# A change to a kernel

A Trainium2 kernel in raw Bass. Each change is traced through the code before it is run; then its result is given, and at the end why.

## The inputs

From the reference program:

~~~python
kernel_name = 'mk_flamingo_gated_d1_seqx_r4_3ad631'
~~~

The reference program's inputs, by name, type and shape:

~~~text
x: float32 [8, 512, 256]
ctx_1024: float32 [8, 1024, 256]
g_xattn: float32 [1]
g_ffn: float32 [1]
L0_xattn_Wq1: float32 [256, 256]
L0_xattn_Wk1: float32 [256, 256]
L0_xattn_Wv1: float32 [256, 256]
L0_xattn_Wq2: float32 [256, 256]
L0_xattn_Wk2: float32 [256, 256]
L0_xattn_Wv2: float32 [256, 256]
L0_xattn_fc1_w: float32 [256, 256]
L0_xattn_fc1_b: float32 [256]
L0_xattn_fc2_w: float32 [256, 256]
L0_xattn_fc2_b: float32 [256]
L0_xattn_ln1_g: float32 [256]
L0_xattn_ln1_b: float32 [256]
L0_xattn_ln2_g: float32 [256]
L0_xattn_ln2_b: float32 [256]
L0_xattn_ln3_g: float32 [256]
L0_xattn_ln3_b: float32 [256]
L0_ffn_Wr: float32 [256, 8]
L0_ffn_W1: float32 [8, 256, 1024]
L0_ffn_b1: float32 [8, 1024]
L0_ffn_W2: float32 [8, 1024, 256]
L0_ffn_b2: float32 [8, 256]
~~~

## The kernel

This version passes the check below. Parts that the changes do not touch are left out, as marked.

~~~python
from contextlib import ExitStack
import concourse.bass as bass
from concourse import mybir
F32 = mybir.dt.float32
F16 = mybir.dt.float16
I32 = mybir.dt.int32
U32 = mybir.dt.uint32
ALU = mybir.AluOpType
ACT = mybir.ActivationFunctionType
AX = mybir.AxisListType
P = 128
EPS = 1e-5
MASKED = -3.0e38
# ... lines 14 to 27 stand in the diff
EMPTIED = {
# ... lines 29 to 56 stand in the diff
    def __init__(self, j, offset):
        self.j, self.offset = j, offset
    def times(self, n, plus):
        at = n * self.offset + plus
        return at if self.j is None else self.j * n + at
def flamingo_moe_kernel(nc, x, ctx_in, g_x, g_f, wq1, wk1, wv1, wq2, wk2, wv2, fc1_w, fc1_b, fc2_w, fc2_b,
                        ln1_g, ln1_b, ln2_g, ln2_b, ln3_g, ln3_b, wr, w1, b1, w2, b2, out, xs):
    B, S, D = x.shape
    SK = ctx_in.shape[1]
    E, _, F = w1.shape
    DC, QT, KT = D // P, S // P, SK // P
    FC = F // P
    T = B * S
    CAP = int(T * 1.25 / E)
    SLOTS = 2 * CAP
    ROW = xs.shape[1]
# ... lines 73 to 79 stand in the diff
    with ctx:
        def sb(name, shape, dt=F32):
            return ctx.enter_context(nc.sbuf_tensor(name, shape, dt))
# ... lines 83 to 91 left out
        W_IN = 32
        def load_expert(eng, e):
            eng.dma_start(w1_raw, w1[e].rearrange("(c p) f -> p c f", p=P)).then_inc(w_in, 16)
            eng.dma_start(w2_raw, w2[e].rearrange("(c p) d -> p c d", p=P)).then_inc(w_in, 16)
        attention(nc, locals())
        experts(nc, locals())
def mm3(pe, out, left, right, first=True, last=True):
    (lh, ll), (rh, rl) = left, right
    pe.matmul(out, lh, rh, start=first, stop=False)
    pe.matmul(out, lh, rl, start=False, stop=False)
    return pe.matmul(out, ll, rh, start=False, stop=last)
def attention(nc, g):
# ... lines 104 to 107 left out
    B, S, D, SK, E, F, DC, QT, KT, FC, T, CAP, SLOTS, ROW, TOKEN, WEIGHT, SCALE, SELF_W = (g[n] for n in (
# ... lines 109 to 111 left out
    with ExitStack() as ctx:
        def sb(name, shape, dt=F32):
            return ctx.enter_context(nc.sbuf_tensor(name, shape, dt))
# ... lines 115 to 123 left out
        key2 = sb("key2", [P, SK])
        iota_e = sb("iota_e", [P, E])
# ... lines 126 to 131 stand in the diff
        wr_sb = sb("wr_sb", [P, DC, E])
        a1 = pair("a1", [P, DC, D])
        a2 = pair("a2", [P, DC, D])
        wv1_p, wv2_p = pair("wv1", [P, DC, D]), pair("wv2", [P, DC, D])
        fc1_p, fc2_p = pair("fc1", [P, DC, D]), pair("fc2", [P, DC, D])
        b1_raw = sb("b1_raw", [E * FC + DC, P])
        gates_in = sb("gates_in", [P, 2])
        x_sb = sb("x_sb", [P, QT, D])
        xn = sb("xn", [P, QT, D])
# ... lines 141 to 147 left out
        y1 = sb("y1", [P, QT, D])
        x2 = sb("x2", [P, QT, D])
        x2T = pair("x2T", [P, DC, S])
        c_sb = sb("c_sb", [P, KT, D])
        c_p = pair("c", [P, KT, D])
# ... lines 153 to 156 left out
        p2T = pair("p2T", [P, KT, S])
        c2T = pair("c2T", [P, DC, S])
        x3 = sb("x3", [P, QT, D])
        xr = sb("xr", [P, QT, D])
        x3b = sb("x3b", [P, QT, D])
        x3T = pair("x3T", [P, DC, S])
        fh = sb("fh", [P, DC, S])
        fh_p = pair("fh", [P, DC, S])
        x4 = sb("x4", [P, QT, D])
        x4T = sb("x4T", [P, DC, S])
        rows = sb("rows", [P, QT, ROW])
# ... lines 168 to 173 stand in the diff
        top = [sb(f"top{n}", [P, QT]) for n in range(2)]
        ntop = [sb(f"ntop{n}", [P, QT]) for n in range(2)]
# ... lines 176 to 194 left out
        newly = sb("newly", [P, 2 * E])
        raw_w = {n: sm2[:, i // 2, (i % 2) * DC * D:(i % 2 + 1) * DC * D].rearrange("p (c d) -> p c d", c=DC)
# ... lines 197 to 203 stand in the diff
        banks = {"T": pool_t, "M": pool_m, "S": pool_s}
        ev = {n: sem(n) for n in SIGNALS}
        setup_in, vec_in, const_p, const_v = sem("setup_in"), sem("vec_in"), sem("const_p"), sem("const_v")
        wT_p, wT_v, a_p, a_v, gates = sem("wT_p"), sem("wT_v"), sem("a_p"), sem("a_v"), sem("gates")
        blank_out, settled = sem("blank_out"), sem("settled")
# ... lines 209 to 211 left out
        def done(name, ins):
            ins.then_inc(ev[name], unit(name))
        def need(eng, name, it, k=None):
            n, k = SIGNALS[name], SIGNALS[name] - 1 if k is None else k
            eng.wait_ge(ev[name], it.times(n * unit(name), 1 + (k + 1) * unit(name)))
        def before(eng, name, it):
            eng.wait_ge(ev[name], it.times(SIGNALS[name] * unit(name), 1))
        def live(i, step):
            return 0 <= i - LAG[step[0]] < B
        def fills_in(pool, i):
            return [(s, k) for s in ORDER if live(i, s) for k in range(FILLS[pool].get(s, 0))]
        def fill(pool, step, k, i):
            index = fills_in(pool, i).index((step, k))
            assert len(fills_in(pool, i)) % 2 == 0
            return index
        def bank_of(pool, step, k, at):
            return banks[pool][fill(pool, step, k, at[0]) % 2]
        def open_fill(pe, pool, step, k, at):
            i, j = at
# ... lines 231 to 241 stand in the diff
            else:
                number = numbers[was[1]]
            need(pe, event, Iteration(j, i - back - LAG[was[0][0]]), number)
            return banks[pool][index % 2]
        def walk(eng, body):
            def one(i, j):
# ... lines 248 to 258 stand in the diff
                if n != "dispatched":
                    eng.sem_inc(ev[n], 1)
        def settle(eng):
            eng.sem_inc(settled, 1)
# ... lines 263 to 271 left out
        def _(sp):
# ... lines 273 to 277 left out
            sp.dma_start(b1_raw[0:E * FC, :], b1.rearrange("e (c p) -> (e c) p", p=P)).then_inc(vec_in, 16)
            sp.dma_start(b1_raw[E * FC:, :], fc1_b.rearrange("(c p) -> c p", p=P)).then_inc(vec_in, 16)
            sp.dma_start(wr_sb[:], wr.rearrange("(c p) e -> p c e", p=P)).then_inc(vec_in, 16)
            for v, n in ((ln1_g, "g1"), (ln1_b, "o1"), (ln2_g, "g2"), (ln2_b, "o2"), (ln3_g, "g3"), (ln3_b, "o3"),
                         (fc2_b, "fc2_b")):
                sp.dma_start(vec[n][:], v.partition_broadcast(P)).then_inc(vec_in, 16)
# ... lines 284 to 290 stand in the diff
                    before(sp, "ctx_l", it)
                    before(sp, "ctxT_p", it)
                    done("ctx_in", sp.dma_start(c_sb[:], batch(ctx_in, it)))
# ... lines 294 to 300 stand in the diff
            sp.wait_ge(ev["x4_out"], 1 + 16 * B)
            g["load_expert"](sp, 0)
        @block.gpsimd
        def _(pool):
            credit(pool, names[4:20])
# ... lines 306 to 314 stand in the diff
                pool.iota(key1[:, q_seg[t]:q_seg[t] + P * (t + 1)], [[1, P * (t + 1)]], base=0, channel_multiplier=0,
                          allow_small_or_imprecise_dtypes=True).then_inc(const_p, 1)
            pool.iota(key2[:], [[1, SK]], base=0, channel_multiplier=0,
                      allow_small_or_imprecise_dtypes=True).then_inc(const_p, 1)
            pool.iota(iota_e[:], [[1, E]], base=0, channel_multiplier=0,
                      allow_small_or_imprecise_dtypes=True).then_inc(const_p, 1)
            pool.iota(slot_off[:], [[0, QT], [CAP, 2]], base=-1, channel_multiplier=0,
                      allow_small_or_imprecise_dtypes=True).then_inc(const_p, 1)
            pool.iota(token[:], [[P, QT]], base=0, channel_multiplier=1,
                      allow_small_or_imprecise_dtypes=True).then_inc(const_p, 1)
            pool.wait_ge(const_p, 12 + QT)
            pool.affine_select(out=ident[:], in_=ident[:], compare_op=ALU.not_equal, fill=1.0, base=0,
                               pattern=[[-1, P]], channel_multiplier=1).then_inc(const_p, 1)
            pool.affine_select(out=tri[:], in_=tri[:], compare_op=ALU.is_ge, fill=0.0, base=0,
                               pattern=[[1, P]], channel_multiplier=-1).then_inc(const_p, 1)
            for t in range(QT):
                d = key1[:, q_seg[t] + P * t:q_seg[t] + P * (t + 1)]
                pool.affine_select(out=d, in_=d, compare_op=ALU.is_ge, fill=NEVER, base=0, pattern=[[-1, P]],
                                   channel_multiplier=1).then_inc(const_p, 1)
            pool.iota(blank[:, TOKEN:TOKEN + 1].bitcast(I32), [[0, 1]], base=T, channel_multiplier=1).then_inc(const_p, 1)
            pool.wait_ge(const_p, 15 + 2 * QT)
            pool.dma_start(xs.rearrange("(c p) d -> p c d", p=P),
                           blank.unsqueeze(1).to_broadcast([P, E * SLOTS // P, ROW])).then_inc(blank_out, 16)
            pool.dma_start(out[T:T + P, :], blank[:, 0:D]).then_inc(blank_out, 16)
            pool.wait_ge(gates, 1)
            pool.wait_ge(vec_in, 16 * 12)
# ... lines 341 to 352 stand in the diff
                of = vec[offset][:].unsqueeze(1).to_broadcast([P, QT, D])
                done(scaled, pool.tensor_tensor(src[:], src[:], sc, ALU.mult))
                need(pool, scaled, it)
                done(ready, pool.tensor_tensor(dst[:], src[:], of, ALU.add))
            def step(s, it, at):
                if s == "b_ctx":
# ... lines 359 to 361 left out
                    done("ctx_l", pool.tensor_tensor(c_p[1][:], c_sb[:], c_p[0][:], ALU.subtract))
                if s == "c_x3T":
                    need(pool, "x3", it)
# ... lines 365 to 372 stand in the diff
                if s == "c_fc1":
                    for c in range(DC):
                        need(pool, "fh_h", it, c)
                        if c == 0:
# ... lines 377 to 394 stand in the diff
                    for t in range(QT):
                        for k in range(2):
                            n = 2 * t + k
# ... lines 398 to 407 stand in the diff
            pe.wait_ge(const_p, 13 + QT)
            pe.wait_ge(setup_in, 16 * 8)
            for i, n in enumerate(("wq1", "wk1", "wq2", "wk2")):
                if i >= 2:
                    pe.wait_ge(wT_v, i - 1)
                for eb in range(DC):
# ... lines 414 to 418 left out
            nb = E * FC + DC
            pe.transpose(pool_m[0][:, 0:nb], b1_raw[:], ident[0:nb, 0:nb]).then_inc(wT_p, 1)
# ... lines 421 to 430 left out
            def part(p, *i):
                return p[0][i], p[1][i]
            def turn(src, c, tiles, pool, step, k, at):
                bank = open_fill(pe, pool, step, k, at)
                for n, t in enumerate(tiles):
                    m = pe.transpose(bank[:, n * P:(n + 1) * P], src[:, t, c * P:(c + 1) * P], ident[:])
                return m
# ... lines 438 to 465 left out
            def step(s, it, at):
# ... lines 467 to 516 left out
                if s == "b_p2T":
                    need(pe, "p2", it)
                    for k in range(KT):
                        bank = open_fill(pe, "T", s, k, at)
                        for t in range(QT):
                            m = pe.transpose(bank[:, t * P:(t + 1) * P], sm2[:, t, k * P:(k + 1) * P], ident[:])
                        done("p2T_p", m)
                if s == "c_x4T":
# ... lines 525 to 540 stand in the diff
                    for t in range(QT):
                        for d in range(DC):
                            m = pe.matmul(bank[:, t * E:(t + 1) * E], x4T[:, d, t * P:(t + 1) * P], wr_sb[:, d, :],
                                          start=d == 0, stop=d == DC - 1)
                    done("logits_p", m)
                if s == "a_p1T":
                    need(pe, "p1", it)
                    for k in range(QT):
                        bank = open_fill(pe, "T", s, k, at)
# ... lines 550 to 587 left out
        EVACUATE = {
            "b_ctx": ("T", "ctxT_p", ctxT, "ctxT_h", "ctxT_l", "s2_p"),
            "c_x3T": ("T", "x3T_p", x3T, "x3T_h", "x3T_l", "fc1_p"),
            "b_q2T": ("M", "q2T_p", q2T, "q2T_h", "q2T_l", "s2_p"),
# ... lines 592 to 619 stand in the diff
                        done(high, act.activation(dst, bank_of(pool, s, k, at)[:, 0:w], ACT.Copy))
                if s == "b_ctx":
# ... lines 622 to 628 stand in the diff
                if s == "c_fc1":
                    for c in range(DC):
                        need(act, "fc1_p", it, c)
# ... lines 632 to 637 stand in the diff
                    for t in (b0, b0 + 1):
                        done("p2", act.activation(sm2[:, t, :], sm2[:, t, :], ACT.Exp, bias=ntop[1][:, t:t + 1],
                                                  scale=SCALE, accum_out=total[1][:, t:t + 1]))
                if s == "a_s1":
                    need(act, "nmax1", it)
                    for t in range(QT):
                        o, w = q_seg[t], P * (t + 1)
                        done("p1", act.activation(sm1[:, o:o + w], sm1[:, o:o + w], ACT.Exp,
                                                  bias=ntop[0][:, t:t + 1], scale=SCALE,
# ... lines 647 to 657 left out
        def _(dve):
# ... lines 659 to 663 left out
            dve.tensor_copy(b1T[:], pool_m[0][:, 0:E * FC + DC]).then_inc(wT_v, 1)
            for n, p in (("wv1", wv1_p), ("wv2", wv2_p), ("fc1", fc1_p), ("fc2", fc2_p)):
                ins = dve.tensor_copy(p[0][:], raw_w[n])
            ins.then_inc(const_v, 1)
            dve.wait_ge(const_v, 1)
            for n, p in (("wv1", wv1_p), ("wv2", wv2_p), ("fc1", fc1_p), ("fc2", fc2_p)):
                ins = dve.tensor_tensor(p[1][:], raw_w[n], p[0][:], ALU.subtract)
            ins.then_inc(const_v, 1)
            for i, p in enumerate((a1, a2)):
                dve.wait_ge(a_p, i + 1)
                src = pool_s[i][:, 0:DC * D].rearrange("p (c d) -> p c d", c=DC)
                dve.tensor_copy(p[0][:], src).then_inc(const_v, 1)
                dve.wait_ge(const_v, 3 + i)
                dve.tensor_tensor(p[1][:], src, p[0][:], ALU.subtract).then_inc(a_v, 1)
            dve.wait_ge(const_p, 17 + 2 * QT)
            def norm_stats(n, it, src, width):
                for t in range(QT):
                    done(f"bn{n}", dve.bn_stats(stat[n][:, t, :], src[:, t, 0:width]))
                need(dve, f"bn{n}", it)
                settle(dve)
# ... lines 684 to 695 stand in the diff
                need(dve, e, it)
                ins = dve.tensor_scalar(nz_k[n][:], bank_of("M", s, 0, at)[:, 0:tiles], 0.0, None, ALU.not_equal)
                done(nz, ins)
                need(dve, lp, it)
                ins = dve.tensor_reduce(length[n][:], bank_of("M", s, 1, at)[:, 0:tiles], AX.X, ALU.add)
# ... lines 701 to 711 left out
                need(dve, name, it, 2)
            def step(s, it, at):
# ... lines 714 to 734 stand in the diff
                    count(0, QT, s, at, it, SELF_W, key1, mask1)
                if s in ("b_s2a", "b_s2b"):
                    b0 = 0 if s == "b_s2a" else 2
# ... lines 738 to 744 left out
                        ins = dve.tensor_tensor_reduce(sm2[:, t, :], bank_of("S", s, n, at)[:], mask2[:], 1.0,
                                                       -3.4e38, ALU.add, ALU.max, top[1][:, t:t + 1])
# ... lines 747 to 764 left out
                if s == "c_fc2":
                    need(dve, "x3b", it)
                    before(dve, "x4_out", it)
                    for h in range(2):
                        need(dve, "fc2_p", it, h)
# ... lines 770 to 792 stand in the diff
                        o = (t % 2) * D
# ... lines 794 to 807 stand in the diff
                    need(dve, "route", it, r[0])
                    r[0] += 1
                if s == "c_logits":
                    need(dve, "logits_p", it)
                    ins = dve.tensor_copy(lg[:], bank_of("M", s, 0, at)[:, 0:QT * E].rearrange(
# ... lines 813 to 858 left out
def experts(nc, g):
    (w1, w2, b2, out, xs, ident, b1T, w_in, w1_raw, w2_raw) = (g[n] for n in (
        "w1", "w2", "b2", "out", "xs", "ident", "b1T", "w_in", "w1_raw", "w2_raw"))
    D, E, F, DC, FC, T, SLOTS, ROW, TOKEN, WEIGHT, CAP, W_IN = (g[n] for n in (
        "D", "E", "F", "DC", "FC", "T", "SLOTS", "ROW", "TOKEN", "WEIGHT", "CAP", "W_IN"))
    CH = 2 * P
    NCH = SLOTS // CH
    PAIR = 2 * NCH
    HF = FC // 2
    assert SLOTS % CH == 0 and E % 2 == 0
    with ExitStack() as ctx:
        def sb(name, shape, dt=F32):
            return ctx.enter_context(nc.sbuf_tensor(name, shape, dt))
# ... lines 872 to 879 left out
        xT_p = [[sb(f"sxT_{n}{h}", [P, DC, CH], F16) for h in "hl"] for n in range(2)]
# ... lines 881 to 885 left out
        bias = [sb(f"bias{n}", [P, FC]) for n in range(2)]
        zero1 = sb("zero1", [P, 1], I32)
        bank_x = [psum(f"bank_x{n}", [P, DC, CH]) for n in range(2)]
        bank_h = [psum(f"bank_h{n}", [P, 2, CH]) for n in range(4)]
        bank_y = [psum(f"bank_y{n}", [P, 2, D]) for n in range(2)]
        N = {"w_h": 4, "w_l": 4, "b2_in0": 1, "b2_in1": 1, "slot_in0": NCH, "slot_in1": NCH, "xT_f": PAIR, "xT_h": PAIR, "xT_l": PAIR,
# ... lines 892 to 894 left out
        ev = {n: sem("e_" + n) for n in N}
# ... lines 896 to 898 left out
        def done(n, ins):
            ins.then_inc(ev[n], unit(n))
        CREDIT = 64
        def upto(eng, n, j, k):
            eng.wait_ge(ev[n], j * (N[n] * unit(n)) + (CREDIT + k * unit(n)))
        def credit(eng, names):
            for n in names:
                if n != "added":
                    eng.sem_inc(ev[n], CREDIT)
# ... lines 908 to 913 left out
            def two_experts(j, last):
                for h in range(2):
                    upto(sp, "y_b", j, 2 * NCH * (h - 1))
                    done(f"b2_in{h}", sp.dma_start(b2_bc[h][:], b2[j * 2 + h].partition_broadcast(P)))
                    for c in range(NCH):
                        n = h * NCH + c
                        upto(sp, "y_w", j, 2 * n - 2)
                        upto(sp, "dest", j, 2 * n - 2)
                        done(f"slot_in{n % 2}", sp.dma_start(slot_x[n % 2][:], xs_v[j * PAIR + n]))
                        if c == 1 and not (last and h == 1):
                            upto(sp, "w_l", j, 2 * h + 2)
                            g["load_expert"](sp, j * 2 + (h + 1))
# ... lines 926 to 929 left out
        def _(pool):
# ... lines 931 to 939 left out
            def two_experts(j, last):
                for n in range(PAIR):
                    for t in range(2):
                        k = 2 * n + t
                        upto(pool, f"slot_in{n % 2}", j, n // 2 + 1)
                        upto(pool, "y_w", j, k + 1)
                        done("dest", pool.tensor_tensor(
                            dest[t][:], slot_x[n % 2][:, t, TOKEN:TOKEN + 1].bitcast(I32), zero1[:], ALU.add))
                        upto(pool, "dest", j, k + 1)
                        pool.sem_inc(zeroed, 1)
                        done("added", pool.indirect_dma_start(
                            out, bass.IndirectOffsetOnAxis(ap=dest[t][:].bitcast(U32), axis=0), ys[t][:], None,
                            compute_op=ALU.add, oob_is_err=True))
                        if n % NCH == 2 and t == 0 and not (last and n > NCH):
                            split_low(j, n // NCH + 1)
                        pool.wait_ge(ev["added"], j * (16 * 2 * PAIR) + 16 * (k + 1))
                        pool.sem_inc(ev["ys_free"], 1)
# ... lines 957 to 961 left out
        def _(pe):
            credit(pe, names[8:12])
            def turn(j, n):
                upto(pe, f"slot_in{n % 2}", j, n // 2 + 1)
                upto(pe, "xT_l", j, n - 1)
                for d in range(DC):
                    for t in range(2):
# ... lines 969 to 978 stand in the diff
                    for b in range(HF):
                        k = n * HF + b
                        upto(pe, "hid_l", j, k - 3)
                        bank = bank_h[k % 4]
                        for f2 in range(2):
                            f = 2 * b + f2
                            for d in range(DC):
                                fs = slice(f * P, (f + 1) * P)
# ... lines 987 to 992 stand in the diff
                            if t == 0 and f % 2 == 0:
                                upto(pe, "hid_l", j, n * HF + f // 2 + 1)
                            ts = slice(t * P, (t + 1) * P)
                            m = mm3(pe, bank_y[n % 2][:, t, :],
# ... lines 997 to 1002 stand in the diff
            def split_high(j, h):
                act.wait_ge(w_in, j * (2 * W_IN) + W_IN * (h + 1))
                upto(act, "y_f", j, NCH * (h - 1))
                done("w_h", act.activation(w1_p[h % 2][0][:], w1_raw, ACT.Copy))
                done("w_h", act.activation(w2_p[h % 2][0][:], w2_raw, ACT.Copy))
                done("bias", act.activation(bias[h % 2][:], b1T[:, bass.ds((j * 2 + h) * FC, FC)], ACT.Copy))
            def two_experts(j, last):
                for n in range(PAIR):
# ... lines 1011 to 1019 stand in the diff
                        upto(act, "hid_l", j, k - 1)
                        for f2 in range(2):
                            f = 2 * b + f2
# ... lines 1023 to 1043 stand in the diff
                        if b == 0:
                            upto(dve, "y_f", j, n - 1)
                        fs = slice(2 * b, 2 * b + 2)
                        done("hid_h", dve.tensor_copy(hid_p[n % 2][0][:, fs, :], hid[b % 2][:]))
# ... lines 1048 to 1053 stand in the diff
                    for t in range(2):
                        k = 2 * n + t
                        done("y_b", dve.tensor_tensor(yb[t][:], bank_y[n % 2][:, t, :], b2_bc[h][:], ALU.add))
                        upto(dve, "y_b", j, k + 1)
                        upto(dve, "ys_free", j, k - 1)
                        choice = (n % NCH * 2 + t) // (CAP // P)
# ... lines 1060 to 1065 stand in the diff
        'L0_ffn_Wr', 'L0_ffn_W1', 'L0_ffn_b1', 'L0_ffn_W2', 'L0_ffn_b2']
def kernel(**inputs):
# ... lines 1068 to 1081 left out
    xs = nc.dram_tensor("slot_rows", (slots, d + 4), _mybir.dt.float32, kind="Internal").ap()
# ... lines 1083 to 1085 left out
~~~

## The check

Each version is built for the chip and then run in the instruction-level simulator with its race detector on. The run must end, and the outputs must be finite and agree with the reference within bounds. A version can fail by a data race, a semaphore race, a deadlock, NaN or inf, wrong values, a read of memory that it has not written, or a refusal by the build. The simulator fills memory that was never written with NaN and refuses most reads of bytes that still belong to an earlier tile. The race detector takes semaphore waits and drains, with what follows from them, as order. Queue order serves between TensorE's matmuls and transposes, except in the row-tile case below; on another engine it does not order a compute instruction's write after an earlier compute instruction's read, whatever the distance. It also counts as data races, when nothing orders them, two engines on one PSUM bank and 32-partition quadrant, reads included; two matmuls from different row tiles of one tiling mode into one bank and quadrant; and two Pool instructions in which different Q7 cores both read or both write the same 16 partitions, the cores being counted from each operand's start partition. A wait on an engine's compute instruction covers its earlier compute instructions. Most reads of SBUF or PSUM bytes last written under another tensor's name are refused, padding included.

## Change 1, to the kernel above

~~~diff
--- before.py
+++ after.py
@@ -14,14 +14,15 @@
 NEVER = 1.0e9
 SKIP = 30000.0
 ORDER = [
-    "b_ctx", "c_x3T", "b_q2T", "a_ln0", "c_fc1", "b_len", "a_xnT", "b_s2a", "c_fc2", "b_s2b", "c_ln3",
-    "a_q1T", "a_len", "a_s1", "b_p2T", "c_x4T", "b_c2T", "c_logits", "a_p1T", "c_rank", "a_c1T", "b_z2",
-    "b_ln2", "a_z1", "c_slots", "a_ln1", "a_x2T", "c_gone",
+    "b_q2T", "b_ctx", "a_xnT", "b_len", "a_q1T", "b_s2a", "d_send", "c_x3T", "a_len", "b_s2b", "c_fc1",
+    "a_s1", "c_fc2", "a_p1T", "c_n3", "a_c1T", "b_p2T", "c_x4", "a_z1", "c_n4", "a_n1", "b_c2T0", "b_c2T1",
+    "c_x4T", "b_z2", "a_x2T", "z_ln0", "c_logits", "b_n2", "z_n0", "c_rank", "c_slots",
 ]
-LAG = {"a": 0, "b": 1, "c": 2}
+LAG = {"z": 0, "a": 1, "b": 2, "c": 3, "d": 4}
+DEPTH = max(LAG.values())
 FILLS = {
     "T": {"b_ctx": 4, "c_x3T": 2, "a_xnT": 2, "b_p2T": 8, "c_x4T": 2, "a_p1T": 4, "a_x2T": 2},
-    "M": {"b_q2T": 2, "c_fc1": 2, "b_len": 2, "c_fc2": 2, "a_q1T": 2, "a_len": 2, "b_c2T": 2,
+    "M": {"b_q2T": 2, "c_fc1": 2, "b_len": 2, "c_fc2": 2, "a_q1T": 2, "a_len": 2, "b_c2T0": 1, "b_c2T1": 1,
           "c_logits": 1, "a_c1T": 2, "c_rank": 1, "b_z2": 2, "a_z1": 2},
     "S": {"b_s2a": 2, "b_s2b": 2, "a_s1": 2},
 }
@@ -29,28 +30,29 @@
     "b_ctx": ("ctxT_l", range(4)), "c_x3T": ("x3T_l", range(2)), "a_xnT": ("xnT_l", range(2)),
     "b_p2T": ("p2T_l", range(8)), "c_x4T": ("x4T", range(2)), "a_p1T": ("p1T_l", range(4)),
     "a_x2T": ("x2T_l", range(2)), "b_q2T": ("q2T_l", range(2)), "c_fc1": ("fh", range(2)),
-    "c_fc2": ("y3", range(2)), "a_q1T": ("q1T_l", range(2)), "b_c2T": ("c2T_l", range(2)),
+    "c_fc2": ("y3", range(2)), "a_q1T": ("q1T_l", range(2)), "b_c2T0": ("c2T_l", [0]),
+    "b_c2T1": ("c2T_l", [1]),
     "c_logits": ("logits", [0]), "a_c1T": ("c1T_l", range(2)), "c_rank": ("route", [6]),
     "b_z2": ("y2", [1, 3]), "a_z1": ("y1", [1, 3]), "b_s2a": ("sm2", [0, 1]), "b_s2b": ("sm2", [2, 3]),
     "a_s1": ("sm1", [2, 3]), "b_len": (("nz2", "len2"), None), "a_len": (("nz1", "len1"), None),
 }
 SIGNALS = {
     "x_in": 1, "ctx_in": 1, "xr_in": 1, "x4_out": 1, "dispatched": 8,
-    "bn0": 4, "mv0": 1, "ve0": 1, "rstd0": 1, "xn": 1, "xn_h": 1, "xn_l": 1,
+    "bn0": 4, "mv0": 1, "ve0": 1, "rstd0": 1, "nm0": 1, "nb0": 1, "xn": 1, "xn_h": 1, "xn_l": 1,
     "xnT_p": 2, "xnT_h": 2, "xnT_l": 2, "q1T_p": 2, "q1T_h": 2, "q1T_l": 2,
     "e1_p": 1, "nz1": 1, "len1_p": 1, "len1": 1, "mask1": 1, "inv1": 3,
     "s1_p": 2, "sm1": 4, "nmax1": 1, "p1": 4, "p1T_p": 4, "p1T_h": 4, "p1T_l": 4,
     "c1T_p": 2, "c1T_h": 2, "c1T_l": 2, "z1_p": 2, "y1": 4,
-    "bn1": 4, "mv1": 1, "ve1": 1, "rstd1": 1, "yn1": 1, "yg1": 1, "x2": 1,
+    "bn1": 4, "mv1": 1, "ve1": 1, "rstd1": 1, "nm1": 1, "nb1": 1, "yn1": 1, "yg1": 1, "x2": 1,
     "x2T_p": 2, "x2T_h": 2, "x2T_l": 2,
     "ctx_h": 1, "ctx_l": 1, "ctxT_p": 4, "ctxT_h": 4, "ctxT_l": 4,
     "q2T_p": 2, "q2T_h": 2, "q2T_l": 2, "e2_p": 1, "nz2": 1, "len2_p": 1, "len2": 1, "mask2": 1,
     "inv2": 3, "s2_p": 4, "sm2": 4, "nmax2": 2, "p2": 4, "p2T_p": 8, "p2T_h": 8, "p2T_l": 8,
     "c2T_p": 2, "c2T_h": 2, "c2T_l": 2, "z2_p": 2, "y2": 4,
-    "bn2": 4, "mv2": 1, "ve2": 1, "rstd2": 1, "yn2": 1, "yg2": 1, "x3": 1,
+    "bn2": 4, "mv2": 1, "ve2": 1, "rstd2": 1, "nm2": 1, "nb2": 1, "yn2": 1, "yg2": 1, "x3": 1,
     "x3b": 1, "x3T_p": 2, "x3T_h": 2, "x3T_l": 2, "fc1_p": 2, "fh": 2, "fh_h": 2, "fh_l": 2,
-    "fc2_p": 2, "y3": 2, "bn3": 4, "mv3": 1, "ve3": 1, "rstd3": 1, "yn3": 1, "yg3": 1, "yb3": 1, "x4": 1,
-    "bn4": 4, "mv4": 1, "ve4": 1, "rstd4": 1, "rowx": 1, "x4T_p": 2, "x4T": 2,
+    "fc2_p": 2, "y3": 2, "bn3": 4, "mv3": 1, "ve3": 1, "rstd3": 1, "nm3": 1, "nb3": 1, "yn3": 1, "yg3": 1, "xro": 1, "x4": 1,
+    "bn4": 4, "mv4": 1, "ve4": 1, "rstd4": 1, "nm4": 1, "nb4": 1, "rowx": 1, "x4T_p": 2, "x4T": 2,
     "logits_p": 1, "logits": 1, "route": 12, "gap": 1, "gate": 1, "rank_p": 1, "slots": 1, "rows_gone": 1,
 }
 class Iteration:
@@ -73,7 +75,7 @@
     TOKEN, WEIGHT = D, D + 1
     SCALE = 1.0 / 4.0
     SELF_W = P * QT * (QT + 1) // 2
-    assert D == 256 and S == 512 and SK == 1024 and E == 8 and CAP % P == 0 and B > 2
+    assert D == 256 and S == 512 and SK == 1024 and E == 8 and CAP % P == 0 and B > DEPTH
     q_seg = [P * t * (t + 1) // 2 for t in range(QT)]
     k_seg = [P * (t * QT - t * (t - 1) // 2) for t in range(QT)]
     ctx = ExitStack()
@@ -126,6 +128,7 @@
         slot_off = sb("slot_off", [P, QT, 2])
         neg_half = sb("neg_half", [P, QT])
         eps = sb("eps", [P, QT])
+        neg_one = sb("neg_one", [P, QT])
         token = sb("token", [P, QT])
         taken = sb("taken", [P, 2 * E], F16)
         vec = {n: sb(n + "_bc", [P, D]) for n in ("g1", "o1", "g2", "o2", "g3", "o3", "fc2_b")}
@@ -168,6 +171,8 @@
         stat = [sb(f"stat{n}", [P, QT, 6]) for n in range(5)]
         mv = [sb(f"mv{n}", [P, QT, 2]) for n in range(5)]
         ve = [sb(f"ve{n}", [P, QT]) for n in range(5)]
+        nm = [sb(f"nm{n}", [P, QT]) for n in range(5)]
+        nb = [sb(f"nb{n}", [P, QT]) for n in range(5)]
         rstd = [sb(f"rstd{n}", [P, QT]) for n in range(5)]
         nz_k = [sb("nz_k1", [P, QT], F16), sb("nz_k2", [P, KT], F16)]
         length = [sb(f"length{n}", [P, 1]) for n in range(2)]
@@ -197,7 +202,7 @@
                  for i, n in enumerate(("wq1", "wk1", "wq2", "wk2", "wv1", "wv2", "fc1", "fc2"))}
         wT = {n: t[:, :, 0:D] for n, t in (("wq1", fh), ("wk1", x4T))}
         wT["wq2"], wT["wk2"] = fh[:, :, D:2 * D], x4T[:, :, D:2 * D]
-        blank = x3[:, 0:2, :].rearrange("p t d -> p (t d)")[:, 0:ROW]
+        blank = rows[:, 0, :]
         pool_t = [psum(f"bank_t{n}", [P, 512]) for n in range(2)]
         pool_m = [psum(f"bank_m{n}", [P, 512]) for n in range(2)]
         pool_s = [psum(f"bank_s{n}", [P, 1024]) for n in range(2)]
@@ -231,11 +236,12 @@
             index = fill(pool, step, k, i)
             if index >= 2:
                 was, back = fills_in(pool, i)[index - 2], 0
-            elif i > 0:
-                was, back = fills_in(pool, i - 1)[index - 2], 1
-                assert j is None or was == fills_in(pool, i)[index - 2]
             else:
-                return banks[pool][index % 2]
+                back = next((n for n in range(1, i + 1) if fills_in(pool, i - n)), None)
+                if back is None:
+                    return banks[pool][index % 2]
+                was = fills_in(pool, i - back)[index - 2]
+                assert j is None or (back == 1 and was == fills_in(pool, i)[index - 2])
             event, numbers = EMPTIED[was[0]]
             if was[0] == "b_len" or was[0] == "a_len":
                 event, number = event[was[1]], 0
@@ -248,11 +254,11 @@
                 for s in ORDER:
                     if live(i, s):
                         body(s, Iteration(j, i - LAG[s[0]]), (i, j))
-            for i in (0, 1):
+            for i in range(DEPTH):
                 one(i, None)
-            with eng.Fori(0, B - 2) as j:
-                one(2, j)
-            for i in (B, B + 1):
+            with eng.Fori(0, B - DEPTH) as j:
+                one(DEPTH, j)
+            for i in range(B, B + DEPTH):
                 one(i, None)
         def credit(eng, names):
             for n in names:
@@ -284,7 +290,7 @@
             sp.dma_start(gates_in[:, 0:1], g_x.partition_broadcast(P)).then_inc(vec_in, 16)
             sp.dma_start(gates_in[:, 1:2], g_f.partition_broadcast(P)).then_inc(vec_in, 16)
             def step(s, it, at):
-                if s == "a_ln0":
+                if s == "z_ln0":
                     before(sp, "xn", it)
                     done("x_in", sp.dma_start(x_sb[:], batch(x, it)))
                 if s == "b_ctx":
@@ -294,7 +300,7 @@
                 if s == "c_x3T":
                     before(sp, "x4", it)
                     done("xr_in", sp.dma_start(xr[:], batch(x, it)))
-                if s == "c_ln3":
+                if s == "c_x4":
                     need(sp, "x4", it)
                     done("x4_out", sp.dma_start(out_rows(it), x4[:]))
             walk(sp, step)
@@ -306,9 +312,9 @@
             pool.memset(ident[:], 0.0).then_inc(const_p, 1)
             pool.memset(tri[:], 1.0).then_inc(const_p, 1)
             pool.memset(ones[:], 1.0).then_inc(const_p, 1)
-            pool.memset(blank, 0.0).then_inc(const_p, 1)
             pool.memset(neg_half[:], -0.5).then_inc(const_p, 1)
             pool.memset(eps[:], EPS).then_inc(const_p, 1)
+            pool.memset(neg_one[:], -1.0).then_inc(const_p, 1)
             pool.memset(taken[:], 0.0).then_inc(const_p, 1)
             pool.memset(rows[:], 0.0).then_inc(const_p, 1)
             for t in range(QT):
@@ -341,12 +347,15 @@
             for n in ("g3", "o3"):
                 pool.tensor_scalar(vec[n][:], vec[n][:], tanh_g[:, 0:1], None, ALU.mult).then_inc(const_p, 1)
             pool.wait_ge(const_p, 17 + 2 * QT)
-            pool.wait_ge(blank_out, 32)
             def norm_rstd(n, it):
                 need(pool, f"mv{n}", it)
                 done(f"ve{n}", pool.tensor_tensor(ve[n][:], mv[n][:, :, 1], eps[:], ALU.add))
+                done(f"nm{n}", pool.tensor_tensor(nm[n][:], mv[n][:, :, 0], neg_one[:], ALU.mult))
                 need(pool, f"ve{n}", it)
                 done(f"rstd{n}", pool.tensor_tensor(rstd[n][:], ve[n][:], neg_half[:], ALU.pow))
+                need(pool, f"nm{n}", it)
+                need(pool, f"rstd{n}", it)
+                done(f"nb{n}", pool.tensor_tensor(nb[n][:], nm[n][:], rstd[n][:], ALU.mult))
             def affine(n, it, src, dst, scale, offset, scaled, ready):
                 need(pool, f"yn{n}", it)
                 sc = vec[scale][:].unsqueeze(1).to_broadcast([P, QT, D])
@@ -365,8 +374,9 @@
                     before(pool, "y3", it)
                     fb = vec["fc2_b"][:].unsqueeze(1).to_broadcast([P, QT, D])
                     done("x3b", pool.tensor_tensor(x3b[:], x3[:], fb, ALU.add))
-                if s == "a_ln0":
+                if s == "z_ln0":
                     norm_rstd(0, it)
+                if s == "z_n0":
                     need(pool, "xn_h", it)
                     before(pool, "c1T_p", it)
                     done("xn_l", pool.tensor_tensor(xn_p[1][:], xn[:], xn_p[0][:], ALU.subtract))
@@ -377,18 +387,28 @@
                             before(pool, "fc2_p", it)
                         done("fh_l", pool.tensor_tensor(fh_p[1][:, c, :], fh[:, c, :], fh_p[0][:, c, :],
                                                         ALU.subtract))
-                if s == "c_ln3":
+                    need(pool, "xr_in", it)
+                    before(pool, "x4", it)
+                    ob = vec["o3"][:].unsqueeze(1).to_broadcast([P, QT, D])
+                    done("xro", pool.tensor_tensor(xr[:], xr[:], ob, ALU.add))
+                if s == "c_fc2":
                     norm_rstd(3, it)
-                    affine(3, it, x4, x4, "g3", "o3", "yg3", "yb3")
+                if s == "c_n3":
+                    need(pool, "yn3", it)
+                    sc = vec["g3"][:].unsqueeze(1).to_broadcast([P, QT, D])
+                    done("yg3", pool.tensor_tensor(x4[:], x4[:], sc, ALU.mult))
+                if s == "c_x4":
                     norm_rstd(4, it)
-                if s == "b_ln2":
+                if s == "a_z1":
+                    norm_rstd(1, it)
+                if s == "a_n1":
+                    before(pool, "y2", it)
+                    affine(1, it, y1, x2, "g1", "o1", "yg1", "x2")
+                if s == "b_z2":
                     norm_rstd(2, it)
+                if s == "b_n2":
                     affine(2, it, x3, x3, "g2", "o2", "yg2", "x3")
-                if s == "a_ln1":
-                    norm_rstd(1, it)
-                    before(pool, "y2", Iteration(it.j, it.offset))
-                    affine(1, it, y1, x2, "g1", "o1", "yg1", "x2")
-                if s == "c_slots":
+                if s == "d_send":
                     need(pool, "slots", it)
                     need(pool, "rowx", it)
                     settle(pool)
@@ -398,10 +418,15 @@
                             done("dispatched", pool.indirect_dma_start(
                                 xs, bass.IndirectOffsetOnAxis(ap=slot[:, n:n + 1].bitcast(U32), axis=0),
                                 rows[:, t, :], None, bounds_check=E * SLOTS - 1, oob_is_err=False))
-                if s == "c_gone":
-                    pool.wait_ge(ev["dispatched"], it.times(16 * 2 * QT, 16 * 2 * QT))
+                if s == "c_n4":
+                    SENT = 16 * 2 * QT
+                    if it.j is not None or it.offset > 0:
+                        pool.wait_ge(ev["dispatched"], it.times(SENT, 0))
+                    else:
+                        pool.wait_ge(blank_out, 32)
                     pool.sem_inc(ev["rows_gone"], 1)
             walk(pool, step)
+            pool.wait_ge(ev["dispatched"], 16 * 2 * QT * B)
         @block.tensor
         def _(pe):
             credit(pe, names[20:40])
@@ -525,16 +550,16 @@
                     need(pe, "rowx", it)
                     for c in range(DC):
                         done("x4T_p", turn(rows, c, range(QT), "T", s, c, at))
-                if s == "b_c2T":
+                if s in ("b_c2T0", "b_c2T1"):
+                    c = int(s[-1])
                     need(pe, "ctx_l", it)
-                    for c in range(DC):
-                        bank = open_fill(pe, "M", s, c, at)
-                        for k in range(KT):
-                            if c == 0:
-                                need(pe, "p2T_l", it, k)
-                            m = mm3(pe, bank[:], part(c_p, slice(None), k, slice(c * P, (c + 1) * P)),
-                                    part(p2T, slice(None), k, slice(None)), k == 0, k == KT - 1)
-                        done("c2T_p", m)
+                    bank = open_fill(pe, "M", s, 0, at)
+                    for k in range(KT):
+                        if c == 0:
+                            need(pe, "p2T_l", it, k)
+                        m = mm3(pe, bank[:], part(c_p, slice(None), k, slice(c * P, (c + 1) * P)),
+                                part(p2T, slice(None), k, slice(None)), k == 0, k == KT - 1)
+                    done("c2T_p", m)
                 if s == "c_logits":
                     need(pe, "x4T", it)
                     bank = open_fill(pe, "M", s, 0, at)
@@ -592,28 +617,33 @@
             "a_xnT": ("T", "xnT_p", xnT, "xnT_h", "xnT_l", "s1_p"),
             "a_q1T": ("M", "q1T_p", q1T, "q1T_h", "q1T_l", "s1_p"),
             "b_p2T": ("T", "p2T_p", p2T, "p2T_h", "p2T_l", "c2T_p"),
-            "b_c2T": ("M", "c2T_p", c2T, "c2T_h", "c2T_l", "z2_p"),
+            "b_c2T0": ("M", "c2T_p", c2T, "c2T_h", "c2T_l", "z2_p"),
+            "b_c2T1": ("M", "c2T_p", c2T, "c2T_h", "c2T_l", "z2_p"),
             "a_p1T": ("T", "p1T_p", p1T, "p1T_h", "p1T_l", "c1T_p"),
             "a_c1T": ("M", "c1T_p", c1T, "c1T_h", "c1T_l", "z1_p"),
             "a_x2T": ("T", "x2T_p", x2T, "x2T_h", "x2T_l", "q2T_p"),
         }
+        def number(s, k):
+            return 1 if s == "b_c2T1" else k
         def where(s, k, t):
             if s == "b_ctx":
                 return t[:, k // 2, (k % 2) * 512:(k % 2 + 1) * 512], 512
             if s == "a_p1T":
                 w = P * (QT - k)
                 return t[:, k_seg[k]:k_seg[k] + w], w
-            return t[:, k, :], 512
+            return t[:, number(s, k), :], 512
         @block.scalar
         def _(act):
             credit(act, names[40:70])
             act.wait_ge(vec_in, 16 * 12)
             act.activation(tanh_g[:], gates_in[:], ACT.Tanh).then_inc(gates, 1)
+            NORMS = {"z_n0": (0, x_sb, xn, "xn"), "a_n1": (1, y1, y1, "yn1"), "b_n2": (2, x3, x3, "yn2"),
+                     "c_n3": (3, x4, x4, "yn3"), "c_n4": (4, x4, rows, "rowx")}
             def step(s, it, at):
                 if s in EVACUATE:
                     pool, filled, t, high, _, reader = EVACUATE[s]
                     for k in range(FILLS[pool][s]):
-                        need(act, filled, it, k)
+                        need(act, filled, it, number(s, k))
                         if k == 0:
                             before(act, reader, it)
                         dst, w = where(s, k, t[0])
@@ -622,7 +652,20 @@
                     need(act, "ctx_in", it)
                     before(act, "c2T_p", it)
                     done("ctx_h", act.activation(c_p[0][:], c_sb[:], ACT.Copy))
-                if s == "a_xnT":
+                for ln, (n, src, dst, ready) in NORMS.items():
+                    if s == ln:
+                        need(act, f"nb{n}", it)
+                        if n == 0:
+                            before(act, "y1", it)
+                            before(act, "xn_l", it)
+                            before(act, "xnT_p", it)
+                        if n == 4:
+                            need(act, "rows_gone", it)
+                        for t in range(QT):
+                            m = act.activation(dst[:, t, 0:D], src[:, t, :], ACT.Identity, bias=nb[n][:, t:t + 1],
+                                               scale=rstd[n][:, t:t + 1])
+                        done(ready, m)
+                if s == "z_n0":
                     need(act, "xn", it)
                     before(act, "c1T_p", it)
                     done("xn_h", act.activation(xn_p[0][:], xn[:], ACT.Copy))
@@ -632,6 +675,9 @@
                         before(act, "fh_l", it)
                         done("fh", act.activation(fh[:, c, :], bank_of("M", s, c, at)[:], ACT.Relu,
                                                   bias=b1T[:, E * FC + c:E * FC + c + 1]))
+                        need(act, "fh", it, c)
+                        before(act, "fc2_p", it)
+                        done("fh_h", act.activation(fh_p[0][:, c, :], fh[:, c, :], ACT.Copy))
                 if s in ("b_s2a", "b_s2b"):
                     b0 = 0 if s == "b_s2a" else 2
                     need(act, "nmax2", it, b0 // 2)
@@ -684,12 +730,6 @@
                 for t in range(QT):
                     ins = dve.bn_aggr(mv[n][:, t, :], stat[n][:, t, :])
                 done(f"mv{n}", ins)
-            def normalise(n, it, src, dst, ready):
-                need(dve, f"rstd{n}", it)
-                for t in range(QT):
-                    ins = dve.tensor_scalar(dst[:, t, 0:D], src[:, t, :], mv[n][:, t, 0:1], rstd[n][:, t:t + 1],
-                                            ALU.subtract, ALU.mult)
-                done(ready, ins)
             def count(n, tiles, s, at, it, width, key, mask):
                 e, nz, lp, ln, mk = ("e1_p", "nz1", "len1_p", "len1", "mask1") if n == 0 else \
                     ("e2_p", "nz2", "len2_p", "len2", "mask2")
@@ -714,21 +754,14 @@
                 if s in EVACUATE:
                     pool, _, t, high, low, _ = EVACUATE[s]
                     for k in range(FILLS[pool][s]):
-                        need(dve, high, it, k)
+                        need(dve, high, it, number(s, k))
                         dst, w = where(s, k, t[1])
                         hi, _ = where(s, k, t[0])
                         ins = dve.tensor_tensor(dst, bank_of(pool, s, k, at)[:, 0:w], hi, ALU.subtract)
                         done(low, ins)
-                if s == "a_ln0":
+                if s == "z_ln0":
                     need(dve, "x_in", it)
                     norm_stats(0, it, x_sb, D)
-                    before(dve, "y1", it)
-                    before(dve, "xn_l", it)
-                    normalise(0, it, x_sb, xn, "xn")
-                if s == "c_fc1":
-                    for c in range(DC):
-                        need(dve, "fh", it, c)
-                        done("fh_h", dve.tensor_copy(fh_p[0][:, c, :], fh[:, c, :]))
                 if s == "b_len":
                     count(1, KT, s, at, it, SK, key2, mask2)
                 if s == "a_len":
@@ -770,23 +803,20 @@
                         src = bank_of("M", s, h, at)[:].rearrange("p (t d) -> p t d", t=2)
                         ins = dve.tensor_tensor(x4[:, 2 * h:2 * h + 2, :], src, x3b[:, 2 * h:2 * h + 2, :], ALU.add)
                         done("y3", ins)
-                if s == "c_ln3":
                     need(dve, "y3", it)
                     norm_stats(3, it, x4, D)
-                    normalise(3, it, x4, x4, "yn3")
-                    need(dve, "yb3", it)
-                    need(dve, "xr_in", it)
+                if s == "c_x4":
+                    need(dve, "yg3", it)
+                    need(dve, "xro", it)
                     done("x4", dve.tensor_tensor(x4[:], x4[:], xr[:], ALU.add))
                     need(dve, "x4", it)
                     norm_stats(4, it, x4, D)
-                    before(dve, "rows_gone", it)
-                    normalise(4, it, x4, rows, "rowx")
                 if s in ("b_z2", "a_z1"):
                     n, z, y, res, dst = (1, "z2_p", "y2", x2, x3) if s == "b_z2" else (0, "z1_p", "y1", xn, y1)
                     invert(n, it, "p2" if n else "p1")
                     if n:
-                        before(dve, "x3T_p", Iteration(it.j, it.offset))
-                        before(dve, "x3b", Iteration(it.j, it.offset))
+                        before(dve, "x3T_p", it)
+                        before(dve, "x3b", it)
                     for t in range(QT):
                         if t % 2 == 0:
                             need(dve, z, it, t // 2)
@@ -794,14 +824,8 @@
                         ins = dve.scalar_tensor_tensor(dst[:, t, :], bank_of("M", s, t // 2, at)[:, o:o + D],
                                                        inv[n][:, t:t + 1], res[:, t, :], ALU.mult, ALU.add)
                         done(y, ins)
-                if s == "b_ln2":
-                    need(dve, "y2", it)
-                    norm_stats(2, it, x3, D)
-                    normalise(2, it, x3, x3, "yn2")
-                if s == "a_ln1":
-                    need(dve, "y1", it)
-                    norm_stats(1, it, y1, D)
-                    normalise(1, it, y1, y1, "yn1")
+                    need(dve, y, it)
+                    norm_stats(2 if n else 1, it, dst, D)
                 r = [0]
                 def link(ins):
                     done("route", ins)
@@ -969,10 +993,9 @@
                         m = pe.transpose(bank_x[n % 2][:, d, t * P:(t + 1) * P],
                                          slot_x[n % 2][:, t, d * P:(d + 1) * P], ident[:])
                 done("xT_f", m)
-            with pe.Fori(0, E // 2) as j:
+            def two_experts(j, last):
                 for n in range(PAIR):
                     h = n // NCH
-                    turn(j, n)
                     if n % NCH == 0:
                         upto(pe, "w_l", j, 2 * h + 2)
                     upto(pe, "xT_l", j, n + 1)
@@ -987,6 +1010,8 @@
                                 m = mm3(pe, bank[:, f2, :], (w1_p[h][0][:, d, fs], w1_p[h][1][:, d, fs]),
                                         (xT_p[n % 2][0][:, d, :], xT_p[n % 2][1][:, d, :]), d == 0, d == DC - 1)
                         done("h_f", m)
+                    if not (last and n == PAIR - 1):
+                        turn(j, n + 1)
                     upto(pe, "y_b", j, 2 * n - 2)
                     for t in range(2):
                         for f in range(FC):
@@ -997,6 +1022,10 @@
                                     (hid_p[n % 2][0][:, f, ts], hid_p[n % 2][1][:, f, ts]),
                                     (w2_p[h][0][:, f, :], w2_p[h][1][:, f, :]), f == 0, f == FC - 1)
                     done("y_f", m)
+            turn(0, 0)
+            with pe.Fori(0, E // 2 - 1) as j:
+                two_experts(j, False)
+            two_experts(E // 2 - 1, True)
         @block.scalar
         def _(act):
             credit(act, names[12:14])
@@ -1011,9 +1040,6 @@
                     h = n // NCH
                     if n % NCH == 0:
                         upto(act, "bias", j, h + 1)
-                    upto(act, "xT_f", j, n + 1)
-                    upto(act, "h_f", j, HF * (n - 1))
-                    done("xT_h", act.activation(xT_p[n % 2][0][:], bank_x[n % 2][:], ACT.Copy))
                     for b in range(HF):
                         k = n * HF + b
                         upto(act, "h_f", j, k + 1)
@@ -1023,21 +1049,29 @@
                             m = act.activation(hid[b % 2][:, f2, :], bank_h[k % 4][:, f2, :], ACT.Gelu,
                                                bias=bias[h][:, f:f + 1])
                         done("gelu", m)
+                    if not (last and n == PAIR - 1):
+                        slots_high(j, n + 1)
                     if n % NCH == 2 and not (last and h == 1):
                         split_high(j, h + 1)
+            def slots_high(j, n):
+                upto(act, "xT_f", j, n + 1)
+                upto(act, "h_f", j, HF * (n - 1))
+                done("xT_h", act.activation(xT_p[n % 2][0][:], bank_x[n % 2][:], ACT.Copy))
             split_high(0, 0)
+            slots_high(0, 0)
             with act.Fori(0, E // 2 - 1) as j:
                 two_experts(j, False)
             two_experts(E // 2 - 1, True)
         @block.vector
         def _(dve):
             credit(dve, names[14:])
-            with dve.Fori(0, E // 2) as j:
+            def slots_low(j, n):
+                upto(dve, "xT_h", j, n + 1)
+                done("xT_l", dve.tensor_tensor(xT_p[n % 2][1][:], bank_x[n % 2][:], xT_p[n % 2][0][:],
+                                               ALU.subtract))
+            def two_experts(j, last):
                 for n in range(PAIR):
                     h = n // NCH
-                    upto(dve, "xT_h", j, n + 1)
-                    done("xT_l", dve.tensor_tensor(xT_p[n % 2][1][:], bank_x[n % 2][:], xT_p[n % 2][0][:],
-                                                   ALU.subtract))
                     for b in range(HF):
                         k = n * HF + b
                         upto(dve, "gelu", j, k + 1)
@@ -1048,6 +1082,8 @@
                         upto(dve, "hid_h", j, k + 1)
                         done("hid_l", dve.tensor_tensor(hid_p[n % 2][1][:, fs, :], hid[b % 2][:],
                                                         hid_p[n % 2][0][:, fs, :], ALU.subtract))
+                    if not (last and n == PAIR - 1):
+                        slots_low(j, n + 1)
                     upto(dve, "y_f", j, n + 1)
                     if n % NCH == 0:
                         upto(dve, f"b2_in{h}", j, 1)
@@ -1060,6 +1096,10 @@
                         done("y_w", dve.tensor_scalar(ys[t][:], yb[t][:],
                                                       slot_x[n % 2][:, t, WEIGHT + choice:WEIGHT + choice + 1], None,
                                                       ALU.mult))
+            slots_low(0, 0)
+            with dve.Fori(0, E // 2 - 1) as j:
+                two_experts(j, False)
+            two_experts(E // 2 - 1, True)
 _INS = ['x', 'ctx_1024', 'g_xattn', 'g_ffn', 'L0_xattn_Wq1', 'L0_xattn_Wk1', 'L0_xattn_Wv1', 'L0_xattn_Wq2',
         'L0_xattn_Wk2', 'L0_xattn_Wv2', 'L0_xattn_fc1_w', 'L0_xattn_fc1_b', 'L0_xattn_fc2_w', 'L0_xattn_fc2_b',
         'L0_xattn_ln1_g', 'L0_xattn_ln1_b', 'L0_xattn_ln2_g', 'L0_xattn_ln2_b', 'L0_xattn_ln3_g', 'L0_xattn_ln3_b',
~~~

### Trace

1. The hunks in order.
- ORDER, LAG, DEPTH: five stages (z 0, a 1, b 2, c 3, d 4). `b_c2T` is split into two one-fill steps.
- EMPTIED and SIGNALS: `nm*`, `nb*` and `xro` added, `yb3` gone.
- The assert becomes `B > DEPTH`; small tiles `neg_one`, `nm`, `nb` are added.
- `blank` becomes `rows[:, 0, :]`.
- `open_fill` searches back, and `walk` has four prologue and four epilogue trips.
- SP steps are renamed.
- Pool: memset swap, `nb`, `xro`, `d_send`, `c_n4`, final `dispatched` wait.
- PE: c2T split. ACT: the normalisations and `fh_h`. DVE: the stats move earlier.
- Experts: PE `turn`, ACT `slots_high` and DVE `slots_low` run one chunk ahead, with the last pair peeled.

2. Build checks. CAP = 80·B must divide by 128, so B is a multiple of 8 and `B > 4` holds. M fills per full walk: five two-fill steps before the split (`c_fc1`, `b_len`, `c_fc2`, `a_q1T`, `a_len`), then `a_c1T`, `a_z1`, `b_z2` (6), c2T0+c2T1 (2), and logits+rank (2): even. In partial walks c2T0 and c2T1 are live together, as are logits and rank, so parity holds. At i=4 with j set, `fills_in(3)` equals `fills_in(4)` because z and d have no fills, so `back == 1` and the assert holds. For i=1 the search finds nothing and returns a bank. `b_c2T1` has was[1]=0 and numbers [1], which is c2T_l number 1. SIGNALS has about 122 names, below the 256 semaphores on the core, of which some are reserved, even with the rest.

3. Constants. `memset(blank)` goes and `memset(neg_one)` comes, so there are still 8 memsets and 12+QT before `affine_select`. Is `rows` zeroed before the token iota? The wait `const_p, 12 + QT` covers that memset. The blank DMAs read rows after 15+2QT. Who overwrites rows next? ACT at `c_n4`, after `need rows_gone`. Pool increments that for batch 0 only after `wait_ge(blank_out, 32)`. The first scatter to xs, `d_send` of batch 0, is later on Pool. Closed.

4. `c_n4` and `d_send`. Walk i has d batch i−4 and c batch i−3. The first loop trip i=4 has c offset 1 and waits 128·1+128j; `d_send` of batch j stands earlier on Pool, giving 128(j+1). Tail i=B=8: offset 5, wait 640, batches 0..4 sent. Walk 11 sends batch 7, and the last wait is 1024. `dispatched` gets no credit, which matches `times(SENT, 0)`. DVE lost `before(rows_gone)`: can it write slot or the weight columns under a DMA in flight? It gets there after `logits_p`, which follows x4T, x4T_p, rowx and rows_gone. That chain orders it, assuming the left-out route lines all stand behind `logits_p`, as their step does.

5. Does Pool block at `a_n1`? `before(pool, "y2", it)` with a batch m wants y2 of batch m−1, computed by DVE at `b_z2` of the same walk, later in ORDER. Between them: c2T needs ctx_l (Pool, `b_ctx`, earlier) and p2T_l. `c_x4T` needs rowx, hence nb4 (Pool `c_x4`, earlier) and rows_gone (Pool `c_n4`, earlier). `b_z2` needs x3T_p and x3b of the batch before, from this walk's c steps, earlier. Nothing there wants Pool beyond `a_n1`. No cycle.

6. The other waits along the walk. ACT `c_n3` wants nb3, from Pool `c_fc2`, from mv3, from fc2_p, from fh_l: all earlier. Pool `c_n4` stands after `norm_rstd(1)`, which wants mv1 at DVE `a_z1`; that depends on z1_p and on c1T, whose high half is evacuated by ACT before `c_n4`. ACT `z_n0` wants y1, xnT_p, c1T_p of the batch before, all from a steps earlier in the walk.

7. Statistics buffers now read on Pool and ACT. Can DVE rewrite mv0 of batch m while Pool reads m−1? x_in of m waits xn of m−1, which waited nb0. mv1: DVE has seen x2T_h of m−1, hence x2. mv2: `before x3T_p`. mv3: x4 of m−1 waited yg3. mv4: yg3 of m is a later Pool instruction than the reads of m−1. rstd and nb: each Pool rewrite follows mv of the new batch, which follows ACT's use of the old; for 0, Pool also waited xn_h, and for 4 DVE has seen x4T, hence rowx. nm is rewritten after nb of the batch before by the same chains.

8. Data buffers. y1: DVE's write follows x2 of m−1 through x2T. x2: Pool waits y2. x4: DVE `c_fc2` waits x4_out, and ACT's rowx read is covered through logits_p. x3: ACT works in place after nb2, and Pool after yn2. xr: SP waits x4 of m−1, and Pool adds o3 after xr_in. xn: ACT waits y1, xn_l, xnT_p. `fh_h` on ACT waits fh and fc2_p, and Pool waits `fh_h`. The bias and scale operands are [P,1] SBUF, legal for ACT; the need on nb covers rstd, an earlier Pool instruction.

9. Credits. The slices shift with the new names, so some signals are credited by another engine. Can a wait meet a producer's increment instead of a credit? DVE enters its walk after `const_p 17 + 2*QT`, which stands behind ACT's gates, and after PE's transposes. ACT's first walk wait is nb0, behind DVE's mv0, so the credits of PE, Pool, ACT and DVE are ordered before it. SP's first `before xn` can be met only by the credit, since xn needs x_in.

10. Arithmetic. x·rstd + (−mean·rstd) equals the old form up to rounding. x4 = yn·g3 + (x + o3) is the old sum regrouped. An all-zero row still gives exactly 0 for the zero tests.

11. Experts: B=8 gives SLOTS 1280, NCH 5, PAIR 10. `turn(j, 10)` waits slot_in0 at 5j+6, the next pair's first load, and xT_l at 10j+9, freeing bank_x[0] from chunk 8. `turn(n+1)` needs slot n+1, whose load waits y_w and dest 2n, that is chunk n−1: DVE finishes that before hid of n. ACT `slots_high(n+1)` waits all h_f of n−1 and earlier, so xT_p[(n+1)%2] is free. `slots_low` follows xT_h. At n=2 ACT runs `slots_high(3)` first, wanting slot 3, wanting dest 4, which Pool gave in n=1, before `split_low`. The peeled last pair skips the extra turn on all three engines. slot_x reload for n+2 waits y_w of n, behind its transpose. yb reuse is covered by `upto(dve, "y_b", j, k + 1)` of the preceding step, which covers the earlier y_w.

12. Space grows by eleven 16-byte tiles; the total cannot be formed. The riskiest new access is ACT's write of `rows`, lately the blank source and now sent a walk late; `need(act, "rows_gone", it)` behind the `blank_out` and `dispatched` waits closes it. No fault is found, so a pass is forecast, with residual doubt in the left-out route and settle lines.

Verdict before the run: it passes the check (chance of passing: 80 in 100).

### Result

The version passed the check.

## Why change 1 passed

A near version failed with a data race:

~~~text
RaceCondition: Single-core race (core 0)
WRITE(x3) without proper synchronization with prior op READ(x3) that updates blank_out to 16, but this WRITE only waited on blank_out >= 0. The prior op is SDMA packets on SWDGE queue 0 (qPoolDynamic) engines 0,1,2,3,4,5,6,7,8,9,10,11,12,13,14,15 (#0 on engine 0).
Prior Instruction I-210 :  PL DMACopy wait:S[const_p]>=24 out=[dt.float32@slot_rows_set:[[260, 128], [33280, 80], [1, 260]]] in=[dt.float32@x3_set:[[1024, 128], [0, 80], [1, 260]]] queue=qPoolDynamic mode=Copy oob_is_err=True cce_op=AluOpType.bypass single_packet=False ant_dge_precooked=False  update:S[blank_out]+=16
[cut]
~~~

From that version to this one (the hunks that bear on the fault; 6 others are left out):

~~~diff
--- before.py
+++ after.py
@@ -203,5 +203,5 @@
         wT = {n: t[:, :, 0:D] for n, t in (("wq1", fh), ("wk1", x4T))}
         wT["wq2"], wT["wk2"] = fh[:, :, D:2 * D], x4T[:, :, D:2 * D]
-        blank = x3[:, 0:2, :].rearrange("p t d -> p (t d)")[:, 0:ROW]
+        blank = rows[:, 0, :]
         pool_t = [psum(f"bank_t{n}", [P, 512]) for n in range(2)]
         pool_m = [psum(f"bank_m{n}", [P, 512]) for n in range(2)]
~~~

The easiest place to break is the source of the two fill DMAs that update `blank_out`. The change drops Pool's `pool.wait_ge(blank_out, 32)` ahead of the walk, so the first writer of the source must be ordered by something later.

In the near version `blank` is still a view of `x3`. The message names a READ(x3) by the `slot_rows` DMA and a WRITE(x3) that waited only for `blank_out >= 0`. The writer is not printed. It is likely DVE's `scalar_tensor_tensor` into `x3` at `b_z2` of batch 0, in walk 2. Pool's remaining `blank_out` wait stands at `c_n4` of batch 0, in walk 3, too late.

Here `blank = rows[:, 0, :]`. ACT first rewrites the D data columns of those rows at `c_n4`, after `need(act, "rows_gone", it)`; the few columns beyond D are written by lines left out of the print. Pool gives that signal for batch 0 only after `pool.wait_ge(blank_out, 32)`. Later batches wait for `dispatched` instead. The original kernel kept the `x3` view safe because Pool waited before its walk, and `b_z2` hangs on Pool's walk.

The deciding rule, from the message and the check: a compute write over a DMA's source needs a chain of semaphore waits or drains from the completed DMA read. The Trainium skill's page on DMA agrees that only the full count of the completion semaphore means the data has landed.

The trace in hindsight. The forecast was right. Steps 3 and 12 decided it: they name `rows` as the new fill source and close it with `rows_gone` behind `blank_out`, exactly what the near version's `x3` lacked. The recount agrees: 8 memsets plus 4+QT iotas give 12+QT; `dispatched` reaches 128(j+1) against a wait of 128+128j, 640 at walk 8 and 1024 at the end; 122 signals; eleven small tiles. One count in step 2 is false: it names five two-fill M steps before the split and omits `b_q2T`, so there are six besides `a_c1T` and `a_z1`; `b_q2T` has two fills, so the parity it argues for still holds. Step 4 rests on left-out route lines for the slot and weight columns, and step 9 on the unprinted order of `names`; step 12 could not total the space. The pass settles these for this build and simulator run; a chip run is not run.

To carry over. When a start-up wait on a DMA is moved into a later step, find the first writer of every byte the DMA reads and follow a semaphore chain from the full completion count to it; if the source is borrowed from another buffer, check that buffer's first writer in the new step order.
